# A change to a kernel

A Trainium2 kernel in raw Bass. Each change is traced through the code before it is run; then its result is given, and at the end why.

## The inputs

From the reference program:

~~~python
kernel_name = 'mk_adaln_attn_ffn_d1_seqx_r4_b85a25'
~~~

The reference program's inputs, by name, type and shape:

~~~text
x: float32 [64, 64, 512]
itok_B_1_198: int32 [64]
itok_B_0_6: int32 [64]
L0_cond_weights: float32 [200, 64, 64]
L0_attn_Wq: float32 [512, 512]
L0_attn_bq: float32 [512]
L0_attn_Wk: float32 [512, 256]
L0_attn_bk: float32 [256]
L0_attn_Wv: float32 [512, 256]
L0_attn_bv: float32 [256]
L0_attn_Wo: float32 [512, 512]
L0_attn_bo: float32 [512]
L0_attn_Wr: float32 [512, 16]
L0_attn_br: float32 [16]
L0_cond2_W: float32 [512, 512]
L0_cond2_A: float32 [8, 16, 512]
L0_cond2_Bm: float32 [8, 512, 16]
L0_cond2_scalings: float32 [8]
L0_ffn_gate_W_packed: int32 [4096, 256]
L0_ffn_gate_scales: float32 [4096, 16]
L0_ffn_up_W_packed: int32 [4096, 256]
L0_ffn_up_scales: float32 [4096, 16]
L0_ffn_down_W_packed: int32 [512, 2048]
L0_ffn_down_scales: float32 [512, 128]
~~~

## The kernel

This version passes the check below. Parts that the changes do not touch are left out, as marked.

~~~python
from contextlib import ExitStack
import numpy as np
import concourse.bass as bass
from concourse import mybir
F32 = mybir.dt.float32
F32R = mybir.dt.float32r
I32 = mybir.dt.int32
U32 = mybir.dt.uint32
BF16 = mybir.dt.bfloat16
ALU = mybir.AluOpType
ACT = mybir.ActivationFunctionType
AX_X = mybir.AxisListType.X
P = 128
HEADS, KV_HEADS, HD = 16, 8, 32
ROPE_THETA = 1000000.0
RANK, ADAPTERS = 16, 8
TOK = 256
# ... lines 18 to 22 left out
HI, LO = 0, 1
THREE = [(HI, HI), (HI, LO), (LO, HI)]
def build(nc, a, out):
    B, C, D = a["x"].shape
    NCP = a["gate_packed"].shape[0]
    KC = D // P
    NB = TOK // C
    NP = NB // 2
    NT = B // NB
    NF = B * C // TILE
    NE = TILE // TOK
# ... lines 34 to 49 left out
    with ExitStack() as ctx:
# ... lines 51 to 64 left out
        with ExitStack() as token_stage:
            sb = sb_in(token_stage)
            ps = ps_in(token_stage)
            wq = sb("wq", [P, 2, KC, 512], F32R)
            wk = sb("wk", [P, 2, KC, 256], F32R)
# ... lines 70 to 81 left out
            x1T = sb("x1T", [P, 2, KC, TOK], F32R)
            hs = sb("hs", [P, 2, KC, TOK], F32R)
# ... lines 84 to 111 left out
            rope_in = sb("rope_in", [P, 2, 2, TOK], F32)
            rope_sin = sb("rope_sin", [P, 2, TOK], F32)
# ... lines 114 to 117 left out
            xa = sb("xa", [P, TOK], F32)
            z_sb = xa[0:HEADS, :]
            k_whole = sb("k_whole", [P, 2, TOK], F32R)
            xa_parts = sb("xa_parts", [P, 2, TOK], F32R)
# ... lines 122 to 127 left out
            pv = ps("pv", [P, 2, 2, 2, C], F32)
            turn = pv[:].rearrange("p g r b c -> p g (r b c)").rearrange("p g (s n) -> p (g s) n", n=P)
# ... lines 130 to 154 left out
        raw_hi, raw_lo = sem("raw_hi"), sem("raw_lo")
# ... lines 156 to 160 left out
        hs_hi = sem("hs_hi")
# ... lines 162 to 206 left out
        def uses_before(it, name):
            bank = BANK[name]
            def count(names):
                return sum(BANK[x] == bank for x in names)
            if isinstance(it, str) and it == AHEAD:
                return count(HEAD[:HEAD.index(name)])
            before = USES[:USES.index(name)]
            if isinstance(it, int) and it == 0:
                return count(HEAD) + count([x for x in before if x not in TAIL])
            start = count(HEAD) - count(TAIL)
            if isinstance(it, str) and it == BEHIND:
                return start + (NT - 1) * count(USES) + count(TAIL) + count(BODY) + count(TAIL[:TAIL.index(name)])
            if isinstance(it, int) and it == NT - 1:
                return start + it * count(USES) + count([x for x in before if x not in HEAD])
            return start + it * count(USES) + count(before)
# ... lines 222 to 226 left out
        RAW = [("wr", wr, HEADS, 0), ("wk", wk, 256, 1), ("wa", wa, P, 2), ("wb", wb, None, 3),
               ("wq", wq, 512, 0), ("wv", wv, 256, 1), ("wo", wo, 512, 0), ("w2", w2, 512, 1)]
        SPLIT = {name: j + 1 for j, (name, *_) in enumerate(RAW)}
        N_CONST = 11
        stages = [w_stage[:, 0], w_stage[:, 1], wa_stage, wb_stage]
        def stage_uses(j):
            return [i for i in range(j) if RAW[i][3] == RAW[j][3]]
        def raw_views(j):
            _, parts, cols, n = RAW[j]
            if cols is None:
                return stages[n][:], parts[:, HI, :], parts[:, LO, :]
            return stages[n][:, :, 0:cols], parts[:, HI], parts[:, LO]
# ... lines 239 to 246 left out
        STEPS = [(v, block) for v, (_, blocks) in enumerate(VISITS) for block in blocks]
# ... lines 248 to 268 left out
        def _(sp):
# ... lines 270 to 276 left out
            def load_raw(j):
                name, _, cols, n = RAW[j]
                if stage_uses(j):
                    sp.wait_ge(raw_lo, stage_uses(j)[-1] + 1)
                sp.dma_start(raw_views(j)[0], a[name] if cols is None else a[name].rearrange("(k p) n -> p k n", p=P)).then_inc(raw_ld[n], 16)
# ... lines 282 to 290 left out
            load_raw(SPLIT["wq"] - 1)
# ... lines 292 to 311 left out
            def iteration(t):
                if t + 2 < NT:
                    sp.wait_ge(residual_ready, t + 1)
                    passed()
                    sp.dma_start(x_in[:, t % 2], x_v[t + 2]).then_inc(x_ld[t % 2], 16)
                if t > 1:
                    store_hidden(t - 2, 1)
                if t < NT - 1:
                    route(t, t + 1)
                if t > 0:
                    store_hidden(t - 1, 0)
                if t == NT - 1:
                    for q in h_stored:
                        sp.wait_ge(q, NE * 16)
                    load_mat(0, H_B11)
                    load_gate_up(1)
                    load_mat(0, H_B21)
                    load_mat(0, H_T2)
                if t < NT - 1:
                    bias(t + 1)
                evacuated(sp, t, "o0")
                passed()
                evacuated(sp, t, "o1")
                passed()
                sp.dma_start(x1_v[t], x1[:]).then_inc(x1_stored, 16)
# ... lines 337 to 355 left out
            for t in range(NT - 1):
                iteration(t)
# ... lines 358 to 362 left out
            iteration(NT - 1)
# ... lines 364 to 421 left out
        def _(pool):
# ... lines 423 to 449 left out
            def split_store(c, n, step, src, parts, dst, order="p n u h -> p n u h"):
                par = n % 2
                if n >= 2 or not (isinstance(c, int) and c == 0):
                    pool.wait_ge(w_stored[par], c * 80 + n // 2 * 16)
# ... lines 454 to 456 left out
                pool.tensor_copy(parts[:, :, HI, :], src).then_inc(w_step, 1)
                pool.wait_ge(w_step, step + 1)
                pool.tensor_tensor(parts[:, :, LO, :], src, parts[:, :, HI, :].bitcast(F32), ALU.subtract).then_inc(w_step, 1)
                pool.wait_ge(w_step, step + 2)
                passed()
                pool.dma_start(dst, parts.bitcast(F32).rearrange(order)).then_inc(w_stored[par], 16)
            def combine(step, dst, plus, minus, op):
                pool.wait_ge(w_step, step)
                pool.tensor_tensor(dst, plus, minus, op).then_inc(w_step, 1)
            def scale_unit(c, k, last=False):
                row = ROW[k]
                s0 = c * WSTEPS + WSTEP[k]
                pool.wait_ge(dq_step, c * 6 * DQ + (k + 1) * DQ)
                pool.tensor_tensor(lut_v[:, row], lut_v[:, row], signed_scale[:].bitcast(F32), ALU.mult).then_inc(w_step, 1)
                if k < 3:
                    load_packed(c, k + 3)
                elif not last:
                    load_packed(c + 1, k - 3)
            def store_unit(c, k):
                row = ROW[k]
                s0 = c * WSTEPS + WSTEP[k]
                if k < 2:
                    split_store(c, k, s0 + 1, lut_v[:, row], w_parts[:, k],
                                d_scr[c].rearrange("p n u k h -> p (n u) k h")[:, :, k], "p n u h -> p (n u) h")
                    return
                chunk = k // 2 - 1
                n0 = 2 + 4 * chunk
                if k % 2 == 0:
                    split_store(c, n0, s0 + 1, lut_v[:, GATE_ROW], w_parts[:, 0], w_scr[c, chunk, :, W_A11:W_A12 + 1])
                    return
                a11, a12 = lut_v[:, GATE_ROW, 0], lut_v[:, GATE_ROW, 1]
                a21, a22 = lut_v[:, UP_ROW, 0], lut_v[:, UP_ROW, 1]
                s1, s2 = lut_v[:, THIRD_ROW, 0], lut_v[:, THIRD_ROW, 1]
                combine(s0 + 1, s1, a21, a22, ALU.add)
                combine(s0 + 2, s2, s1, a11, ALU.subtract)
                split_store(c, n0 + 1, s0 + 3, lut_v[:, THIRD_ROW], w_parts[:, 1], w_scr[c, chunk, :, W_S1:W_S2 + 1])
                combine(s0 + 5, a21, a11, a21, ALU.subtract)
                split_store(c, n0 + 2, s0 + 6, lut_v[:, UP_ROW], w_parts[:, 0], w_scr[c, chunk, :, W_S3:W_A22 + 1])
                combine(s0 + 8, a12, a12, s2, ALU.subtract)
                split_store(c, n0 + 3, s0 + 9, lut_v[:, GATE_ROW, 1:2], w_parts[:, 1, 0:1], w_scr[c, chunk, :, W_S4:W_S4 + 1])
            def spread(it, t, c):
                s0 = (t * 2 + c) * 4
                m = h_mats[:, c]
                evacuated(pool, it, f"h{2 * c}")
                passed()
                evacuated(pool, it, f"h{2 * c + 1}")
                passed()
                pool.tensor_tensor(m[:, H_T1], m[:, H_B12], m[:, H_B11], ALU.subtract).then_inc(h_combined, 1)
                pool.tensor_tensor(m[:, H_T3], m[:, H_B22], m[:, H_B12], ALU.subtract).then_inc(h_combined, 1)
                pool.wait_ge(h_combined, s0 + 1)
# ... lines 507 to 513 stand in the diff
                passed()
                for q in range(NP):
                    ins = pool.tensor_tensor(x1[:, q, :], x_in[:, t % 2, q, :], bo[:], ALU.add)
                ins.then_inc(residual_ready, 1)
                if t > 0:
# ... lines 519 to 524 stand in the diff
                    scale_unit(*unit)
                    store_unit(*unit)
# ... lines 527 to 539 stand in the diff
            store_unit(*UNITS[NT - 1][-1])
            for unit in REST:
                scale_unit(*unit)
                store_unit(*unit)
            with pool.Fori(EARLY, NCP - 1) as c:
                for k in range(6):
                    scale_unit(c, k)
                    store_unit(c, k)
            for k in range(6):
                scale_unit(NCP - 1, k, last=True)
                store_unit(NCP - 1, k)
            for q in w_stored:
                pool.wait_ge(q, NCP * 80)
        @block.tensor
        def _(pe):
            def passed():
                pe.sem_inc(pe_passed, 1)
            def ready(it, name):
                pe.wait_ge(proj_free[BANK[name]], uses_before(it, name) + PRIMED)
                return proj[BANK[name]], proj_full[BANK[name]]
            def products(out_ap, pairs, start=True, stop=True):
                for n, (lhsT, rhs) in enumerate(pairs):
                    ins = pe.matmul(out_ap, lhsT, rhs, start=(start and n == 0), stop=(stop and n == len(pairs) - 1))
                return ins
            def mixing(it, t, tt, par):
                pe.wait_ge(x_ld[par], (tt + 1) * 16)
                pe.wait_ge(mix_ready, t * 2 + 2)
                for name, pair in PAIRS.items():
                    bank, done = ready(it, name)
                    for n, c in enumerate(pair):
                        for q in range(NP):
# ... lines 571 to 576 stand in the diff
                    evacuated(pe, it, name)
                products(bank[0:HEADS, 0:TOK], [(wr[:, i, c, :], hs[:, j, c, :]) for c in range(KC) for i, j in THREE]).then_inc(done, 1)
            def project(it, name, w):
                bank, done = ready(it, name)
                n = int(name[1])
                products(bank[:, 0:TOK], [(w[:, i, c, n * P:(n + 1) * P], hs[:, j, c, :]) for c in range(KC) for i, j in THREE]).then_inc(done, 1)
            def value(it, q):
                bank, done = ready(it, f"v{q}")
                products(bank[:, 0:256], [(hs[:, i, c, q * P:(q + 1) * P], wv[:, j, c, :]) for c in range(KC) for i, j in THREE]).then_inc(done, 1)
            def score(t, q):
                if not (isinstance(t, int) and t == 0):
                    pe.wait_ge(pT_used, (t - 1) * NP + q + 1)
                for b in range(2):
                    pe.matmul(scores[q][:, b].rearrange("p g c -> p (g c)"), batch_rows[:, 2 * q + b, :], bias_rows[:],
                              start=True, stop=False, skip_group_check=True)
                for b in range(2):
                    for gc in range(2):
                        for i, j in THREE:
                            ins = pe.matmul(scores[q][:, b, 4 * gc:4 * gc + 4, :].rearrange("p g c -> p (g c)"),
                                            q_parts[:, i, gc, 2 * q + b].rearrange("p r c -> p (r c)"),
                                            k_diagonal[:, j, 2 * q + b, gc].rearrange("p g c -> p (g c)"),
                                            start=False, stop=(gc == 1 and (i, j) == THREE[-1]), skip_group_check=True)
                ins.then_inc(scores_full, 1)
            def turn_probs(t, q):
                pe.wait_ge(probs_ready, t * NP + q + 1)
                for g in range(KV_HEADS):
                    ins = pe.transpose(pT[q][:, g, :], probs[:, q, g].rearrange("p b c -> p (b c)"), identity[:])
                ins.then_inc(pT_full, 1)
            def attend(it, t, q):
                pe.wait_ge(pT_used, t * NP + q + 1)
                pe.wait_ge(pv_used, t * NP + q + PRIMED)
                pe.wait_ge(turn_used, t * NP + PRIMED)
                evacuated(pe, it, f"v{q}")
                passed()
                for b in range(2):
                    if b == 1:
                        pe.wait_ge(pv_step, t * NP + q + 1)
                        passed()
                    rows = slice(b * C, (b + 1) * C)
                    for g in range(KV_HEADS):
                        gc, i = g // 4, g % 4
                        ins = pe.matmul(pv[32 * i:32 * i + 32, gc, :, b, :], v_sb[rows, q, g, :], probsT[rows, g, :],
                                        start=True, stop=True, tile_position=(b * C, 32 * i))
                    ins.then_inc(pv_step if b == 0 else pv_full, 1)
            def turn_rows(it, t, q):
                evacuated(pe, it, f"o{q}")
                pe.wait_ge(pv_used, (t + 1) * NP + PRIMED)
                pe.wait_ge(turn_used, t * NP + q + PRIMED)
                for c in range(KC):
                    ins = pe.transpose(turn[:, c, :], x1[:, q, c * P:(c + 1) * P], identity[:])
                ins.then_inc(turn_full, 1)
            def out_proj(it, t, q):
                bank, done = ready(it, f"o{q}")
                pe.wait_ge(pv_used, t * NP + q + 1 + PRIMED)
                products(bank[:], [(attnT[:, i, c, :], wo[:, j, c, :]) for c in range(KC) for i, j in THREE]).then_inc(done, 1)
            def adapter_ranks(it, t):
                bank, done = ready(it, "xa")
                pe.wait_ge(turn_used, (t + 1) * NP + PRIMED)
                products(bank[:, 0:TOK], [(wa[:, i, c, :], x1T[:, j, c, :]) for c in range(KC) for i, j in THREE]).then_inc(done, 1)
            def hidden_main(it, n):
                bank, done = ready(it, f"h{n}")
                products(bank[:, 0:TOK], [(w2[:, i, c, n * P:(n + 1) * P], x1T[:, j, c, :]) for c in range(KC) for i, j in THREE], stop=False)
            def hidden_adapter(n):
                products(proj[BANK[f"h{n}"]][:, 0:TOK], [(wb[:, i, n * P:(n + 1) * P], xa_parts[:, j, :]) for i, j in THREE],
                         start=False).then_inc(proj_full[BANK[f"h{n}"]], 1)
            def hidden_first(it, t):
                hidden_main(it, 0)
                hidden_main(it, 1)
                pe.wait_ge(xa_lo, t + 1)
                hidden_adapter(0)
                hidden_adapter(1)
            def hidden_rest(it, n):
                hidden_main(it, n)
                hidden_adapter(n)
            def iteration(t, par, tt_next, do_tail=True, do_head=True):
                it = t
                if not do_tail:
                    pe.wait_ge(raw_lo, SPLIT["wv"])
                value(it, 0)
# ... lines 656 to 661 stand in the diff
                    pe.wait_ge(half, t + 1)
                score(t, 0)
                if do_tail:
                    adapter_ranks(it, t - 1)
# ... lines 666 to 673 stand in the diff
                    hidden_rest(it, 2)
                if do_head:
                    routing(it)
                    project(it, "k0", wk)
                    project(it, "k1", wk)
                turn_probs(t, 1)
                if do_tail:
                    hidden_rest(it, 3)
                if not do_tail:
                    pe.wait_ge(raw_lo, SPLIT["wo"])
                out_proj(it, t, 0)
                attend(it, t, 1)
                if do_head:
                    for n in range(4):
                        project(it, f"q{n}", wq)
                turn_rows(it, t, 0)
                out_proj(it, t, 1)
            mixing(AHEAD, 0, 0, 0)
            pe.wait_ge(const_made, 1)
            pe.wait_ge(raw_lo, SPLIT["wr"])
            routing(AHEAD)
            pe.wait_ge(raw_lo, SPLIT["wk"])
            for name in ("k0", "k1"):
                project(AHEAD, name, wk)
# ... lines 698 to 703 stand in the diff
                iteration(t, t % 2, (t + 1) // 2)
            iteration(NT - 1, 1, 0, do_head=False)
            turn_rows(NT - 1, NT - 1, 1)
            adapter_ranks(BEHIND, NT - 1)
            hidden_first(BEHIND, NT - 1)
            hidden_rest(BEHIND, 2)
            hidden_rest(BEHIND, 3)
            def product(n, bank, w, h, start=True):
                v = STEPS[n // 2][0]
                if n % 2 == 0 and FIRST[n // 2]:
                    pe.wait_ge(h_ld[h], (v + 1) * 16)
                for c in range(2):
                    for i, (u, part) in enumerate(THREE):
                        ins = pe.matmul(bank[:], gu_slot[n % 2][:, w, u, c * P:(c + 1) * P], mat(v, h)[:, c, part, :],
                                        start=(start and c == 0 and i == 0), stop=(c == 1 and i == 2), skip_group_check=True)
                return ins
            def down_chunk(m, k):
                q, e = (SECOND_HALF, k) if k < NE else (FIRST_HALF, k - NE)
                turn = 8 * m + k
                if k == 0:
                    pe.wait_ge(d_ld[m % 2], (m // 2 + 1) * 16)
                if k % NE == 0:
                    pe.wait_ge(inter_ready[q], 2 * m + 2)
                if turn >= 4:
                    pe.wait_ge(acc_added, turn - 3)
                bank = down[turn % 4]
                for j in range(2):
                    for i, (u, part) in enumerate(THREE):
                        ins = pe.matmul(bank[:], inter_parts[:, j, u, q, e * P:(e + 1) * P], d_slot[m % 2][:, j, part, :],
                                        start=(j == 0 and i == 0), stop=(j == 1 and i == 2))
                ins.then_inc(down_full, 1)
            def ffn_unit(n):
                m, j = divmod(n, 2)
                a = bank_a[n % 2]
                def down_of_last_block(k):
                    if m >= 1:
                        down_chunk(m - 1, NE * j + k)
                pe.wait_ge(gu_ld[n % 2], (n // 2 + 1) * 16)
                if n >= 2:
                    pe.wait_ge(gelu_done[SECOND_HALF], n - 1)
                product(n, a, W_A11, H_B11).then_inc(p1_full, 1)
                if n >= 1:
# ... lines 746 to 769 left out
        def _(act):
            def split(j):
                stage, hi, lo = raw_views(j)
                act.wait_ge(raw_ld[RAW[j][3]], (len(stage_uses(j)) + 1) * 16)
                act.activation(hi, stage, ACT.Copy).then_inc(raw_hi, 1)
            def mix_diagonal(t, par):
                act.wait_ge(mix_ld[t % MIXES], (t // MIXES + 1) * NP * 16)
                for b in range(2):
                    rows = slice(b * C, (b + 1) * C)
                    act.activation(mix_tile[rows, par, :, b, :], mix[rows, t % MIXES, :, :], ACT.Copy).then_inc(mix_ready, 1)
            def mixed(it):
                for name, (c, _) in PAIRS.items():
                    bank = full_wait(act, it, name)
                    act.activation(hs[:, HI, c:c + 2, :].rearrange("p k n -> p (k n)"), bank[:], ACT.Copy).then_inc(hs_hi, 1)
            def logits(it):
                bank = full_wait(act, it, "z")
                act.activation(z_sb, bank[0:HEADS, 0:TOK], ACT.Identity, bias=br[:, 0:1]).then_inc(proj_free[BANK["z"]], 1)
            def rope_bias(it, t, c):
# ... lines 788 to 794 left out
                act.activation(rope_in[:, c // 2 % 2, c % 2, :], bank[:, 0:TOK], ACT.Identity, bias=bias).then_inc(proj_free[BANK[name]], 1)
# ... lines 796 to 798 left out
            def k_place(t, part, heads):
                if part == HI:
# ... lines 801 to 807 left out
                    act.activation(k_diagonal[rows, part, :, :, i, :], src[rows].rearrange("p k (b c) -> p b k c", c=C), ACT.Copy).then_inc(k_ready, 1)
            def q_high(t, gc):
                act.wait_ge(rope_done, t * 3 + gc + 2)
                act.activation(q_parts[:, HI, gc].rearrange("p b r c -> p r b c"), rope_in[:, 1 - gc].rearrange("p r (b c) -> p r b c", c=C),
                               ACT.Copy).then_inc(q_hi, 1)
            def exp(t, q):
                act.wait_ge(scores_used, t * NP + q + 1)
                act.activation(probs[:, q], probs[:, q], ACT.Exp, scale=ATT_SCALE).then_inc(exp_done, 1)
            def probs_turned(t, q):
                act.wait_ge(pT_full, t * NP + q + 1)
                act.activation(probsT[:], pT[q], ACT.Copy).then_inc(pT_used, 1)
            def heads_high(t, q):
                act.wait_ge(pv_full, t * NP + q + 1)
                act.activation(attnT[:, HI].rearrange("p k n -> p (k n)"), pv[:].rearrange("p g r b c -> p (g r b c)"), ACT.Copy).then_inc(pv_hi, 1)
            def rows_high(t, q):
                act.wait_ge(turn_full, t * NP + q + 1)
                act.activation(x1T[:, HI, :, q * P:(q + 1) * P], turn[:], ACT.Copy).then_inc(turn_hi, 1)
            def ranks(it):
                evacuated(act, it, "xa")
                act.activation(xa_parts[:, HI, :], xa[:], ACT.Copy).then_inc(xa_hi, 1)
            def hidden(it, t, n):
                bank = full_wait(act, it, f"h{n}")
                if t > 0:
                    act.wait_ge(h_lo, (t - 1) * 2 + n // 2 + 1)
                m = h_mats[:, n // 2]
                dst = m[:, H_B11:H_B12 + 1:H_B12 - H_B11, :] if n % 2 == 0 else m[:, H_B21:H_B22 + 1:H_B22 - H_B21, :]
                act.activation(dst, bank[:, 0:TOK].rearrange("p (q c) -> p q c", q=NP), ACT.Copy).then_inc(proj_free[BANK[f"h{n}"]], 1)
            def hidden_high(t, c):
                act.wait_ge(h_combined, (t * 2 + c) * 4 + 4)
                if c == 1:
                    act.wait_ge(h_stored[0], (t + 1) * 16)
                elif t > 0:
                    act.wait_ge(h_stored[1], t * 16)
                act.activation(h_out[:, :, HI, :], h_mats[:, c, 0:NM, :], ACT.Copy).then_inc(h_hi, 1)
            def iteration(t, par, do_tail=True, do_head=True):
                it = t
                if do_tail:
                    rows_high(t - 1, 1)
                if do_head:
                    mix_diagonal(t + 1, 1 - par)
                exp(t, 0)
                if do_tail:
# ... lines 850 to 857 stand in the diff
                if do_tail:
                    hidden(it, t - 1, 2)
                if do_head:
                    logits(it)
                    rope_bias(it, t + 1, 0)
                    rope_bias(it, t + 1, 1)
                probs_turned(t, 1)
                if do_tail:
                    hidden_high(t - 1, 0)
                if do_head:
                    k_high(t + 1)
                if do_tail:
                    hidden(it, t - 1, 3)
                if do_head:
                    k_place(t + 1, HI, range(4))
                heads_high(t, 1)
                if do_head:
                    k_place(t + 1, LO, (0, 1))
                    rope_bias(it, t + 1, 2)
                    k_place(t + 1, LO, (2,))
                    rope_bias(it, t + 1, 3)
                    k_place(t + 1, LO, (3,))
                    for n in (4, 5):
                        rope_bias(it, t + 1, n)
                rows_high(t, 0)
                if do_head:
                    q_high(t + 1, 0)
                if do_tail:
                    hidden_high(t - 1, 1)
                if do_head:
                    q_high(t + 1, 1)
            split(0)
            split(1)
            act.wait_ge(mix_cleared, 1)
            mix_diagonal(0, 0)
            split(2)
            split(3)
            mixed(AHEAD)
            act.wait_ge(const_ld, N_CONST * 16)
            split(4)
            logits(AHEAD)
            rope_bias(AHEAD, 0, 0)
            rope_bias(AHEAD, 0, 1)
            split(5)
            act.wait_ge(k_cleared, 1)
            k_high(0)
            rope_bias(AHEAD, 0, 2)
            rope_bias(AHEAD, 0, 3)
            k_place(0, HI, range(3))
            rope_bias(AHEAD, 0, 4)
            rope_bias(AHEAD, 0, 5)
# ... lines 909 to 917 stand in the diff
            iteration(NT - 1, 1, do_head=False)
            rows_high(NT - 1, 1)
            ranks(BEHIND)
            for n in range(KC):
                hidden(BEHIND, NT - 1, n)
            def copy_product(n, full, copy, copied, readers):
                act.wait_ge(full, n + 1)
                if n >= 1:
                    act.wait_ge(readers, n)
                act.activation(copy[:], bank_a[n % 2][:], ACT.Copy).then_inc(copied, 1)
            def gelu_first(n):
                act.wait_ge(gate_added[FIRST_HALF], n + 1)
                act.activation(gate[:, FIRST_HALF], gate[:, FIRST_HALF], ACT.Gelu_apprx_tanh).then_inc(gelu_done[FIRST_HALF], 1)
            def gelu_second(n):
                act.wait_ge(p3_full, n + 1)
                if n >= 1:
                    act.wait_ge(inter_done[SECOND_HALF], n)
                act.activation(gate[:, SECOND_HALF], bank_a[n % 2][:], ACT.Gelu_apprx_tanh).then_inc(gelu_done[SECOND_HALF], 1)
            def inter_high(n, q):
                m, j = divmod(n, 2)
                act.wait_ge(inter_done[q], n + 1)
                if m >= 1:
                    act.wait_ge(down_full, 8 * (m - 1) + (4 if q == SECOND_HALF else 8))
                act.activation(inter_parts[:, j, HI, q], up[:, q], ACT.Copy).then_inc(inter_hi[q], 1)
            for n in range(NU):
                copy_product(n, p1_full, copy_p1, p1_copied, gate_added[FIRST_HALF])
                copy_product(n, p6_full, copy_p6, p6_copied, up_added[FIRST_HALF])
                if n == 0:
                    hidden_high(NT - 1, 0)
                elif n == 1:
                    hidden_high(NT - 1, 1)
                elif n % 2 == 0:
                    inter_high(n - 1, FIRST_HALF)
                copy_product(n, p5_full, copy_p5, p5_copied, up_added[SECOND_HALF])
                gelu_first(n)
                gelu_second(n)
                inter_high(n, SECOND_HALF)
                if n % 2 == 1:
                    inter_high(n - 1, FIRST_HALF)
            inter_high(NU - 1, FIRST_HALF)
        @block.vector
        def _(dve):
# ... lines 960 to 1005 left out
            def split(j):
                stage, hi, lo = raw_views(j)
                dve.wait_ge(raw_hi, j + 1)
                dve.tensor_tensor(lo, stage, hi.bitcast(F32), ALU.subtract).then_inc(raw_lo, 1)
            def mixed(t):
                for name, (c, _) in PAIRS.items():
                    dve.wait_ge(hs_hi, t * 2 + c // 2 + 1)
                    hi, lo = (hs[:, u, c:c + 2, :].rearrange("p k n -> p (k n)") for u in (HI, LO))
                    dve.tensor_tensor(lo, proj[BANK[name]][:], hi.bitcast(F32), ALU.subtract).then_inc(proj_free[BANK[name]], 1)
# ... lines 1015 to 1031 left out
            def k_low(t, out):
                dve.wait_ge(k_hi, t + 1)
                dve.tensor_tensor(out, rope_in[:, 0], k_whole[:].bitcast(F32), ALU.subtract).then_inc(k_lo, 1)
            def q_low(t, gc):
                dve.wait_ge(q_hi, t * 2 + gc + 1)
                dve.tensor_tensor(q_parts[:, LO, gc].rearrange("p b r c -> p r b c"), rope_in[:, 1 - gc].rearrange("p r (b c) -> p r b c", c=C),
                                  q_parts[:, HI, gc].rearrange("p b r c -> p r b c").bitcast(F32), ALU.subtract).then_inc(q_ready[gc], 1)
# ... lines 1039 to 1056 left out
            def softmax_shift(t, q):
                dve.wait_ge(scores_full, t * NP + q + 1)
                dve.tensor_reduce(row_max[:, q], scores[q][:], AX_X, ALU.max).then_inc(scores_max, 1)
                dve.wait_ge(scores_max, t * NP + q + 1)
                dve.tensor_tensor(probs[:, q].rearrange("p g b c -> p b g c"), scores[q][:],
                                  row_max[:, q].unsqueeze(3).to_broadcast([P, 2, KV_HEADS, C]), ALU.subtract).then_inc(scores_used, 1)
            def softmax_sum(t, q):
                dve.wait_ge(exp_done, t * NP + q + 1)
                dve.tensor_reduce(row_sum[:, q], probs[:, q].rearrange("p g b c -> p b g c"), AX_X, ALU.add).then_inc(sum_step, 1)
                dve.wait_ge(sum_step, (t * NP + q) * 2 + 1)
                dve.reciprocal(row_inv[:, q], row_sum[:, q]).then_inc(sum_step, 1)
            def normalise(t, q):
                dve.wait_ge(sum_step, (t * NP + q) * 2 + 2)
                pr = probs[:, q].rearrange("p g b c -> p b g c")
                dve.tensor_tensor(pr, pr, row_inv[:, q].unsqueeze(3).to_broadcast([P, 2, KV_HEADS, C]), ALU.mult).then_inc(probs_ready, 1)
            def heads_low(t, q):
                dve.wait_ge(pv_hi, t * NP + q + 1)
                dve.tensor_tensor(attnT[:, LO].rearrange("p k n -> p (k n)"), pv[:].rearrange("p g r b c -> p (g r b c)"),
                                  attnT[:, HI].rearrange("p k n -> p (k n)").bitcast(F32), ALU.subtract).then_inc(pv_used, 1)
            def rows_low(t, q):
                dve.wait_ge(turn_hi, t * NP + q + 1)
                hi, lo = (x1T[:, u, :, q * P:(q + 1) * P] for u in (HI, LO))
                dve.tensor_tensor(lo, turn[:], hi.bitcast(F32), ALU.subtract).then_inc(turn_used, 1)
            def add_residual(it, t, q):
                bank = full_wait(dve, it, f"o{q}")
                if q == 0:
                    dve.wait_ge(residual_ready, t + 1)
                dve.tensor_tensor(x1[:, q, :], bank[:], x1[:, q, :], ALU.add).then_inc(proj_free[BANK[f"o{q}"]], 1)
            def mask_ranks(it, t):
                bank = full_wait(dve, it, "xa")
                dve.tensor_tensor(xa[:].rearrange("p (b c) -> p b c", c=C), bank[:, 0:TOK].rearrange("p (b c) -> p b c", c=C),
                                  adapter_mask[:, bass.ds(t * NB, NB)].unsqueeze(2).to_broadcast([P, NB, C]), ALU.mult).then_inc(proj_free[BANK["xa"]], 1)
            def ranks_low(t):
                dve.wait_ge(xa_hi, t + 1)
                dve.tensor_tensor(xa_parts[:, LO, :], xa[:], xa_parts[:, HI, :].bitcast(F32), ALU.subtract).then_inc(xa_lo, 1)
            def hidden_low(t, c):
                dve.wait_ge(h_hi, t * 2 + c + 1)
                dve.tensor_tensor(h_out[:, :, LO, :], h_mats[:, c, 0:NM, :], h_out[:, :, HI, :].bitcast(F32), ALU.subtract).then_inc(h_lo, 1)
            def iteration(t, do_tail=True, do_head=True):
                it = t
                units = UNITS[t]
                value(it, 0)
                value(it, 1)
# ... lines 1100 to 1107 stand in the diff
                softmax_sum(t, 0)
# ... lines 1109 to 1114 stand in the diff
                if t > 1:
                    hidden_low(t - 2, 1)
                softmax_sum(t, 1)
                normalise(t, 1)
                dequantise(*units[0], 2, DQ - 1)
                heads_low(t, 0)
                if len(units) > 1:
                    dequantise(*units[0], DQ - 1, DQ)
                    dequantise(*units[1], 0, 4)
                if do_head:
                    rope(it, t + 1, 0)
                if do_tail:
                    hidden_low(t - 1, 0)
                if do_head:
                    k_low(t + 1, rope_in[:, 0])
                if len(units) > 1:
                    dequantise(*units[1], 4, DQ - 1)
                if do_head:
                    bound_ranks(t + 1)
                    find_eight(t + 1, 0)
                add_residual(it, t, 0)
                if do_head:
                    strike_eight(t + 1, 0)
                    find_eight(t + 1, 1)
                dequantise(*units[-1], DQ - 1, DQ)
                if do_head:
                    strike_eight(t + 1, 1)
                    find_eight(t + 1, 2)
                heads_low(t, 1)
                if do_head:
                    for r in range(2, TOPK // 8):
                        if r > 2:
                            find_eight(t + 1, r)
                        strike_eight(t + 1, r)
                    keys_masked(t + 1)
                    rope(it, t + 1, 1)
                    rope(it, t + 1, 2)
                add_residual(it, t, 1)
                rows_low(t, 0)
                if do_head:
                    q_low(t + 1, 0)
                    q_low(t + 1, 1)
            for j in range(4):
                split(j)
            dve.wait_ge(const_ld, N_CONST * 16)
            dve.tensor_copy(batch_rows[:], batch_rows_f[:])
            dve.tensor_scalar(adapter_mask[:], adapter_of[:], columns[:, 1:2], adapter_scale[:, 0:1],
                              ALU.is_equal, ALU.mult).then_inc(const_made, 1)
            mixed(0)
            split(4)
# ... lines 1165 to 1171 stand in the diff
            find_eight(0, 1)
            q_low(0, 0)
            strike_eight(0, 1)
            for r in range(2, TOPK // 8):
                find_eight(0, r)
                strike_eight(0, r)
# ... lines 1178 to 1183 stand in the diff
                iteration(t)
            iteration(NT - 1, do_head=False)
            rows_low(NT - 1, 1)
            hidden_low(NT - 2, 1)
            mask_ranks(BEHIND, NT - 1)
            ranks_low(NT - 1)
            def gate_first(n):
                dve.wait_ge(p2_full, n + 1)
                dve.wait_ge(p1_copied, n + 1)
                if n >= 1:
                    dve.wait_ge(inter_done[FIRST_HALF], n)
                dve.tensor_tensor(gate[:, FIRST_HALF], bank_c[:], copy_p1[:], ALU.add).then_inc(gate_added[FIRST_HALF], 1)
            def up_second(n):
                dve.wait_ge(p7_full, n + 1)
                dve.wait_ge(p5_copied, n + 1)
                if n >= 1:
                    dve.wait_ge(inter_ready[SECOND_HALF], n)
                dve.tensor_tensor(up[:, SECOND_HALF], bank_b[:], copy_p5[:], ALU.add).then_inc(up_added[SECOND_HALF], 1)
            def up_first(n):
                dve.wait_ge(p4_full, n + 1)
                dve.wait_ge(p6_copied, n + 1)
                if n >= 1:
                    dve.wait_ge(inter_ready[FIRST_HALF], n)
                dve.tensor_tensor(up[:, FIRST_HALF], bank_b[:], copy_p6[:], ALU.add).then_inc(up_added[FIRST_HALF], 1)
            def gelu_times_up(n, q):
                dve.wait_ge(gelu_done[q], n + 1)
                dve.wait_ge(up_added[q], n + 1)
                dve.tensor_tensor(up[:, q], gate[:, q], up[:, q], ALU.mult).then_inc(inter_done[q], 1)
            def inter_low(n, q):
                dve.wait_ge(inter_hi[q], n + 1)
                dve.tensor_tensor(inter_parts[:, n % 2, LO, q], up[:, q], inter_parts[:, n % 2, HI, q].bitcast(F32), ALU.subtract) \
                   .then_inc(inter_ready[q], 1)
            def add_down(m, k):
                if m < 0:
                    return
                q, e = (SECOND_HALF, k) if k < NE else (FIRST_HALF, k - NE)
                turn = 8 * m + k
                if k % NE == 0:
                    dve.wait_ge(acc_ld[q], (STEPS[m][0] + 1) * 16)
                dve.wait_ge(down_full, turn + 1)
                dve.tensor_tensor(acc[:, q, e], down[turn % 4][:], acc[:, q, e], ALU.add).then_inc(acc_added, 1)
            LATE = REST + [(c, k) for c in range(EARLY, NCP) for k in range(6)]
# ... lines 1226 to 1269 left out
def kernel(**inputs):
# ... lines 1271 to 1277 left out
    B, C, D = x.shape
    MLP = get("L0_ffn_gate_W_packed").shape[0]
    NCP = MLP // 256
    NB = TOK // C
# ... lines 1282 to 1302 left out
    arrays = {
# ... lines 1304 to 1307 left out
        "wq": head_order(get("L0_attn_Wq")),
        "bq": head_order(get("L0_attn_bq")).reshape(4, P).T,
        "wk": get("L0_attn_Wk"),
# ... lines 1311 to 1342 left out
~~~

## The check

Each version is built for the chip and then run in the instruction-level simulator with its race detector on. The run must end, and the outputs must be finite and agree with the reference within bounds. A version can fail by a data race, a semaphore race, a deadlock, NaN or inf, wrong values, a read of memory that it has not written, or a refusal by the build. The simulator fills memory that was never written with NaN and refuses most reads of bytes that still belong to an earlier tile.

## Change 1, to the kernel above

~~~diff
--- before.py
+++ after.py
@@ -507,7 +507,7 @@
                 pool.tensor_tensor(m[:, H_T2], m[:, H_B22], m[:, H_T1], ALU.subtract).then_inc(h_combined, 1)
                 pool.wait_ge(h_combined, s0 + 3)
                 pool.tensor_tensor(m[:, H_T4], m[:, H_B21], m[:, H_T2], ALU.subtract).then_inc(h_combined, 1)
-            def iteration(t):
+            def iteration(t, behind_gather=None):
                 pool.wait_ge(x1_stored, t * 16 + PRIMED)
                 passed()
                 pool.wait_ge(turn_used, t * NP + PRIMED)
@@ -519,6 +519,8 @@
                     store_unit(*UNITS[t - 1][-1])
                 if t + MIXES < NT:
                     gather(t + MIXES)
+                if behind_gather:
+                    behind_gather()
                 if t > 0:
                     spread(t, t - 1, 0)
                 for unit in UNITS[t][:-1]:
@@ -527,13 +529,20 @@
                 if t > 0:
                     spread(t, t - 1, 1)
                 scale_unit(*UNITS[t][-1])
+            def split(j):
+                stage, hi, lo = raw_views(j)
+                pool.wait_ge(raw_hi, j + 1)
+                pool.wait_ge(raw_lo, j)
+                pool.tensor_tensor(lo, stage, hi.bitcast(F32), ALU.subtract).then_inc(raw_lo, 1)
             pool.wait_ge(const_ld, N_CONST * 16)
             pool.wait_ge(x_ld[0], 16)
             gather(2)
             gather(3)
+            split(5)
             load_packed(0, 1)
             load_packed(0, 2)
-            for t in range(NT):
+            iteration(0, lambda: split(7))
+            for t in range(1, NT):
                 iteration(t)
             spread(BEHIND, NT - 1, 0)
             spread(BEHIND, NT - 1, 1)
@@ -571,6 +580,10 @@
                             ins = pe.matmul(bank[:, n * TOK + q * P:n * TOK + (q + 1) * P], x_in[:, par, q, c * P:(c + 1) * P],
                                             mix_tile[:, par, q].rearrange("p b c -> p (b c)"), start=True, stop=True)
                     ins.then_inc(done, 1)
+            def idle_products(count):
+                for _ in range(count):
+                    pe.matmul(pv[:].rearrange("p g r b c -> p (g r b c)")[:, 0:TOK], wk[:, HI, 0, 0:P], hs[:, HI, 0, :],
+                              start=True, stop=True, skip_group_check=True)
             def routing(it):
                 bank, done = ready(it, "z")
                 for name in PAIRS:
@@ -656,6 +669,8 @@
                 value(it, 1)
                 if do_tail:
                     turn_rows(t - 1, t - 1, 1)
+                else:
+                    idle_products(36)
                 pe.wait_ge(bias_ld, (t + 1) * 16)
                 pe.wait_ge(k_ready, (t + 1) * 8)
                 for half in q_ready:
@@ -666,8 +681,11 @@
                 score(t, 1)
                 if do_tail:
                     hidden_first(it, t - 1)
+                if not do_tail:
+                    mixing(it, t + 1, tt_next, 1 - par)
+                    idle_products(16)
                 turn_probs(t, 0)
-                if do_head:
+                if do_tail and do_head:
                     mixing(it, t + 1, tt_next, 1 - par)
                 attend(it, t, 0)
                 if do_tail:
@@ -698,6 +716,7 @@
             pe.wait_ge(raw_lo, SPLIT["wq"])
             for name in ("q0", "q1", "q2", "q3"):
                 project(AHEAD, name, wq)
+            idle_products(10)
             iteration(0, 0, 0, do_tail=False)
             pe.wait_ge(raw_lo, len(RAW))
             for t in range(1, NT - 1):
@@ -850,8 +869,10 @@
                     ranks(it)
                     hidden(it, t - 1, 0)
                     hidden(it, t - 1, 1)
+                if not do_tail:
+                    mixed(it)
                 probs_turned(t, 0)
-                if do_head:
+                if do_tail and do_head:
                     mixed(it)
                 exp(t, 1)
                 heads_high(t, 0)
@@ -909,9 +930,9 @@
             k_place(0, HI, (3,))
             q_high(0, 0)
             k_place(0, LO, range(4))
-            q_high(0, 1)
             split(6)
             split(7)
+            q_high(0, 1)
             iteration(0, 0, do_tail=False)
             for t in range(1, NT - 1):
                 iteration(t, t % 2)
@@ -1100,8 +1121,6 @@
                 if do_tail:
                     rows_low(t - 1, 1)
                 softmax_shift(t, 0)
-                if t == 0:
-                    split(7)
                 if do_tail:
                     mask_ranks(it, t - 1)
                 dequantise(*units[0], 0, 2)
@@ -1109,6 +1128,8 @@
                 if do_tail:
                     ranks_low(t - 1)
                 normalise(t, 0)
+                if t == 0:
+                    dve.wait_ge(raw_lo, len(RAW))
                 softmax_shift(t, 1)
                 if do_head:
                     mixed(t + 1)
@@ -1165,7 +1186,6 @@
             rope(AHEAD, 0, 0)
             k_low(0, first_k_low)
             rope(AHEAD, 0, 1)
-            split(5)
             bound_ranks(0)
             find_eight(0, 0)
             strike_eight(0, 0)
@@ -1178,6 +1198,7 @@
             keys_masked(0)
             rope(AHEAD, 0, 2)
             q_low(0, 1)
+            dve.wait_ge(raw_lo, 6)
             split(6)
             iteration(0, do_tail=False)
             for t in range(1, NT - 1):
~~~

### Trace

1. Hunks in order.
 - Pool `iteration` gains `behind_gather`, called after `gather(t + MIXES)`.
 - A Pool `split(j)` is added: stage, hi, lo, `raw_hi`, `raw_lo`. `split(5)` follows `gather(3)`, and `split(7)` runs inside Pool iteration 0.
 - PE `idle_products(count)`: writes columns 0:256 of `pv`, reads `wk[:, HI, 0, 0:P]` and `hs[:, HI, 0, :]`.
 - PE iteration 0: `idle_products(36)` after `value(it, 1)`; `mixing` moves ahead of `turn_probs(t, 0)`, followed by `idle_products(16)`. `idle_products(10)` runs before iteration 0.
 - ACT iteration 0: `mixed(it)` moves ahead of `probs_turned(t, 0)`. `q_high(0, 1)` moves behind `split(6)` and `split(7)`.
 - DVE: `split(7)` and `split(5)` are removed, with waits `raw_lo >= len(RAW)` and `raw_lo >= 6` added.

2. Increments of `raw_lo`. RAW order is wr 0, wk 1, wa 2, wb 3, wq 4, wv 5, wo 6, w2 7. DVE raises 1 to 5 through `split(0..4)`. Pool's `split(5)` has `pool.wait_ge(raw_lo, j)` = 5 and raises to 6. DVE has `dve.wait_ge(raw_lo, 6)` and `split(6)` raises to 7. Pool waits for 7 and `split(7)` raises to 8. Two engines share the semaphore, but each change of hand passes a wait for the preceding value, so every count has one meaning. PE's `SPLIT["wv"]` = 6, `SPLIT["wo"]` = 7 and `len(RAW)` = 8 keep theirs.

3. Is Pool's subtraction legal? `pool.tensor_tensor(lo, stage, hi.bitcast(F32), ALU.subtract)` has SBUF operands only (GpSimd cannot touch PSUM), and `split_store` already subtracts a bitcast half on Pool. The stage is read after `raw_hi` reaches j + 1, which ACT raises after waiting on `raw_ld`, so the load and the hi half are both covered. The next load into stage 1, `load_raw(7)`, waits for `raw_lo` = stage_uses(7)[-1] + 1 = 6, raised at completion of Pool's read. Closed.

4. Can the new preamble order lock? ACT `split(6)` needs the third load on stage 0, and `load_raw(6)` needs `raw_lo` 5, from DVE `split(4)`. ACT `split(7)` needs the third load on stage 1, and so `raw_lo` 6, from Pool, which needs `raw_hi` 6, from ACT `split(5)`, earlier in ACT order. After it `q_high(0, 1)` raises `q_hi` for DVE's `q_low(0, 1)`; then DVE `split(6)` gives 7; then Pool `split(7)`. No edge printed here returns to ACT's wait. The bodies of `gather` and the SP order around the loads are left out, but the `const_ld` wait that Pool has first is one that ACT and DVE also pass before their `split(4)`.

5. DVE iteration 0 now waits for `raw_lo` 8 after `normalise(t, 0)`. Pool's `split(7)` sits behind the residual adds and `gather(t + MIXES)`. Pool's first waits are met by the PRIMED offsets, and the spread is skipped at t = 0. Nothing printed there needs DVE's second half. This wait is reachable.

6. PE and ACT in iteration 0. PE: `score(t, 0)`, `score(t, 1)`, mixing(it, 1, ...), idle 16, `turn_probs(t, 0)`. ACT: `mix_diagonal(1, 1)`, `exp(t, 0)`, `mixed(it)`, `probs_turned(t, 0)`. Mixing needs `mix_ready` = 1*2 + 2 = 4, which ACT raises before `exp`. `exp` needs `scores_used` 1 from DVE, after score 0. ACT's `mixed` needs only PE's mixing. The bank count from `uses_before` is unchanged: `turn_probs` and `attend` call no `ready`, so mixing keeps its place among the proj uses. No lock follows from the printed lines.

7. The idle writes to `pv`. With C = 64 (two b rows fill 128 partitions), `pv` is 2*2*2*64 = 512 fp32, one bank, of which 256 columns are written. ACT first reads `pv` in `heads_high(0, 0)` after `pv_full`, which PE raises in `attend(0, 0)`, behind all the idle calls, and DVE behind it in `heads_low(0, 0)`. `attend` overwrites every element with `start=True`, so idle values are not consumed. Attend's 64-row tiles come behind `pe.wait_ge(pT_used, ...)`, which needs transposes issued later than the idle products to be complete; MATMULs complete in order. The output side closes.

8. The idle reads, first call. `idle_products(10)` reads `wk` HI, covered by PE's `raw_lo` wait for wk, since DVE's lo follows `raw_hi`. It reads `hs` HI chunk 0, covered by `evacuated(pe, it, name)` in `routing(AHEAD)`, because DVE's `proj_free` follows its wait on `hs_hi`. `idle_products(36)` reads the same generation. The next writer of `hs` is ACT's `mixed(0)`, gated by the proj full count that PE raises in mixing, after those 46 products on the in-order queue. Both calls close.

9. Does the third call, `idle_products(16)`, have the same protection? It follows mixing:
   `ins.then_inc(done, 1)` for each pair, then 16 matmuls with `hs[:, HI, 0, :]`.
   ACT meanwhile runs `bank = full_wait(act, it, name)` and then
   `act.activation(hs[:, HI, c:c + 2, :]...)`, whose first pair has c = 0.
   Once the first pair's `done` arrives, ACT may write chunks 0 and 1. PE issues the second pair and goes straight to the idle matmuls without waiting on `hs_hi` or on evacuation of this generation; the wait `evacuated(pe, it, name)` stands only in `routing(it)`, later in PE order. ACT does not wait for the idle matmuls either, since its gate is the mixing increment issued before them. So an ACT write and 16 PE reads cover the same 256 columns on 128 partitions with no ordering edge either way.

10. Could an edge come from elsewhere? `ready(it, name)` for the second pair would wait for the first pair's evacuation only if both names had the same entry in `BANK`, and that table is left out. Nothing printed shows them sharing one, and sharing would serialise the two pairs of every mixing. In iteration 0 neither `mix_ready` nor `x_ld` tells PE anything about the new `hs`. The wait inside `turn_probs` comes after the reads. The value read is discarded in `pv`, so results stay right, but a race detector judges the accesses.

11. Remaining places. ACT's earlier `mixed` in iteration 0 overwrites `hs` while `value` no longer needs it, as both value products precede mixing on PE. DVE's `mixed(t + 1)` keeps its `hs_hi` waits. ACT's split 7 before `q_high` changes no buffer that is printed as shared. No space is added.

12. Forecast: the split handover and the reordered preamble should hold, and the idle outputs are harmless. The fault expected first is the unordered pair on `hs[:, HI, 0, :]`, ACT's `mixed` in iteration 0 against PE's `idle_products(16)`. The one doubt is the unseen `BANK`, which could order the two only if both mixing pairs sit in one bank. A data race is the likely report.

Verdict before the run: it fails with a data race (chance of passing: 13 in 100).

### Result

The version failed with a data race.

~~~text
RaceCondition: Single-core race (core 0)
WRITE(hs) without proper synchronization with prior op READ(hs) which is PE instruction #211, but this WRITE is only synchronized with PE instructions through #194.
Prior Instruction I-3059 :  PE Matmult out=[dt.float32@pv_set:[[512, 128], [1, 256]]] in=[dt.float32r@hs_set:[[2048, 128], [1, 256]], dt.float32r@wk_set:[[2048, 128], [1, 128]]] start_tensor_calc=True stop_tensor_calc=True tile_size=(128, 128) tile_position=(0, 0) 
Current Instruction I-18795 : ACT Activation wait:S[proj_full2]>=4 out=[dt.float32r@hs_set:[[2048, 128], [1, 512]]] in=[dt.float32@proj2_set:[[512, 128], [1, 512]], 0, 1, 0] func=ActivationFunctionType.Copy  update:S[hs_hi]++1
~~~

## Trying a fix

Step 9 found it: PE #211 is a read of `hs` by `idle_products(16)`, while ACT's write, waiting for `proj_full2` at 4, is ordered only through PE #194. Reading the constant `wk` for both operands removes the conflict without delaying ACT, in all three calls.

~~~diff
--- before.py
+++ after.py
@@ -583,5 +583,5 @@
             def idle_products(count):
                 for _ in range(count):
-                    pe.matmul(pv[:].rearrange("p g r b c -> p (g r b c)")[:, 0:TOK], wk[:, HI, 0, 0:P], hs[:, HI, 0, :],
+                    pe.matmul(pv[:].rearrange("p g r b c -> p (g r b c)")[:, 0:TOK], wk[:, HI, 0, 0:P], wk[:, HI, 0, :],
                               start=True, stop=True, skip_group_check=True)
             def routing(it):
~~~

`wk[:, HI, 0, :]` has the same 256 F32R columns, and PE passes `raw_lo` for `wk` before the first idle call; no later printed line writes `wk`. The real products keep their `hs` waits, and no count or space changes. What remains is a second fault in the moved splits or the earlier mixing, since `gather`, `BANK` and the dequantisation are left out; the printed order closes there. Chance of passing: 87 in 100.

The patched version failed with a data race.

~~~text
RaceCondition: Single-core race (core 0)
WRITE(probsT) without proper synchronization with prior op READ(w_stage) which is Pool instruction #27, but this WRITE is only synchronized with Pool instructions through #17.
Prior Instruction I-1431 :  PL TensorTensor wait:S[raw_lo]>=7 out=[dt.float32r@w2_set+2048:[[4096, 128], [1, 2048]]] in=[dt.float32@w_stage_set+2048:[[4096, 128], [1, 2048]], dt.float32@w2_set:[[4096, 128], [1, 2048]]] op=AluOpType.subtract  update:S[raw_lo]++1
Current Instruction I-18799 : ACT Activation wait:S[pT_full]>=1 out=[dt.float32@probsT_set:[[1024, 128], [1, 1024]]] in=[dt.float32@scores0_set:[[1024, 128], [1, 1024]], 0, 1, 0] func=ActivationFunctionType.Copy  update:S[pT_used]++1
~~~

### A second try, on top of the first

The `hs` report is gone, and a fault that it hid shows. Pool #27, `split(7)`, reads stage 1 of `w_stage`. ACT's `probs_turned(0, 0)` writes `probsT`, which the report puts on the same bytes, and is ordered only through Pool #17. ACT's wait for `pT_full` leads back through `turn_probs(0, 0)` and `probs_ready` to DVE's `normalise(0, 0)`. Before the change DVE's own `split(7)` preceded that normalisation; the change put its replacement, the wait for `raw_lo` at 8, behind it. The release of `probs_ready` therefore does not carry Pool's read. The wait must precede `normalise`. Its place is where `split(7)` stood, behind `softmax_shift(t, 0)`, so that `dequantise`, `softmax_sum` and everything downstream regain the old order; a wait only on ACT would cover less.

~~~diff
--- before.py
+++ after.py
@@ -1122,4 +1122,6 @@
                     rows_low(t - 1, 1)
                 softmax_shift(t, 0)
+                if t == 0:
+                    dve.wait_ge(raw_lo, len(RAW))
                 if do_tail:
                     mask_ranks(it, t - 1)
@@ -1129,6 +1131,4 @@
                     ranks_low(t - 1)
                 normalise(t, 0)
-                if t == 0:
-                    dve.wait_ge(raw_lo, len(RAW))
                 softmax_shift(t, 1)
                 if do_head:
~~~

Pool's read now precedes `probs_ready`, hence `pT_full` and the `probsT` write. Counts and space stay. The risk is a deadlock: Pool reaches `split(7)` through primed waits, residual adds and `gather`, and needs `raw_lo` 7 from DVE's earlier `split(6)`; its `dq_step` wait comes later. The left-out `gather` likely needs nothing from DVE's delayed steps. Another overlap hidden so far remains possible, but the old DVE order is restored. Chance of passing: 85 in 100.

The patched version passed the check.

The run confirms the two patches together; the wait's move was not run alone, nor was the version run on a chip. Both faults are cured, but with more order than needed: the wait could stand directly before `normalise(t, 0)`, so `dequantise` and `softmax_sum` give up their overlap with Pool's `split(7)`. That later place was not run, and the body of `dequantise` is left out. The first forecast's "the printed order closes there" was wrong: `probs_ready` did not carry that read. The second guessed at `gather`, "likely"; no deadlock appeared. Its "The wait must precede `normalise`" is too strict: for the reported pair, a wait for `raw_lo` at 8 on PE before `turn_probs(0, 0)`, or on ACT before `probs_turned(0, 0)`, would give the order too.

## Why change 1 failed

An increment orders only the instructions up to the one that carries it; this follows from the code and the first message. Before the change no filler matmul stood between mixing's increment and the next write of `hs`. By the code, that first pair harms no output: the stale or mixed operand reaches only `pv`, which `attend` overwrites with `start=True` before ACT copies it, and a read does not alter ACT's write (chip not run).

The second fault shows the same rule across engines. When a read moves to another engine, a wait for it or an explicit drain of its engine must stand on the path by which the next writer of those bytes is ordered: before the release that the writer depends on, or between that release and the write. A wait that follows the release on the releasing engine adds nothing to a release already made. Here the read feeds the low half of `w2`, so an early overwrite of the stage could put wrong values into a weight that is used.

The trace in hindsight. Step 9 decided the first fault, with "goes straight to the idle matmuls". The first result settles step 10's doubt about `BANK`: whatever the table holds, it did not order this pair. Step 9's "first pair has c = 0" rested on the left-out `PAIRS`; the first message agrees with it, since ACT's write covers 512 columns from the start of `hs`.

The trace missed the second fault. Step 3's "Closed" holds for `split(5)`, whose stage is next written by `load_raw(7)`; it did not ask who writes the stage's bytes after `split(7)`. Step 5 asked whether the wait for `raw_lo` 8 could be reached, not what had been released before it. Step 11 looked at buffers "printed as shared", while the overlap of `probsT` and `w_stage` lies in lines left out. Step 12's "the split handover and the reordered preamble should hold" was therefore too wide: the counts of step 2 hold, but the handover did not protect the later owner of the stage's bytes. Steps 4 and 5 rested partly on left-out Pool and SP lines; the pass shows no deadlock in the patched version.

To carry over. When instructions are placed after the increment that releases a buffer's next writer, check that they do not read what it writes, or that they wait for its write, or that the writer waits for them too, even if their result is thrown away. When a read moves to another engine, check for every later writer of its bytes that a wait for the read or an explicit drain of its engine lies on the path to that write; a wait behind the release that the writer depends on, on the releasing engine, does not count.
